# A change to a kernel

A Trainium2 kernel in raw Bass. Each change is traced through the code before it is run; then its result is given, and at the end why.

## The inputs

From the reference program:

~~~python
kernel_name = 'mk_decoder_postln_d1_seqx_r4_2cb7d6'
~~~

The reference program's inputs, by name, type and shape:

~~~text
x: float32 [2, 512, 512]
ctx_2048: float32 [2, 1024, 512]
L0_attn_wq_codes: float32 [512, 2048]
L0_attn_wq_scales: float32 [16, 2048]
L0_attn_bq: float32 [2048]
L0_attn_wk_codes: float32 [512, 2048]
L0_attn_wk_scales: float32 [16, 2048]
L0_attn_bk: float32 [2048]
L0_attn_wv_codes: float32 [512, 2048]
L0_attn_wv_scales: float32 [16, 2048]
L0_attn_bv: float32 [2048]
L0_attn_wo_codes: float32 [2048, 512]
L0_attn_wo_scales: float32 [64, 512]
L0_attn_bo: float32 [512]
L0_xattn_W_qkv: float32 [1536, 512]
L0_xattn_W_o: float32 [512, 512]
L0_xattn_beta_q: float32 []
L0_xattn_beta_k: float32 []
L0_xattn_gate: float32 []
L0_xattn_log_tau: float32 []
L0_ffn_w_gate_up: float32 [4096, 512]
L0_ffn_w_down: float32 [512, 2048]
~~~

## The kernel

This version passes the check below. Parts that the changes do not touch are left out, as marked.

~~~python
from contextlib import ExitStack, nullcontext
import concourse.bass as bass
from concourse import mybir
F32 = mybir.dt.float32
F32R = mybir.dt.float32r
BF16 = mybir.dt.bfloat16
I32 = mybir.dt.int32
ALU = mybir.AluOpType
ACT = mybir.ActivationFunctionType
AX = mybir.AxisListType.X
NB, S, D = 2, 512, 512
NH, HD = 16, 128
# ... lines 13 to 18 left out
NJ = 32
HB = [(2 * p + i, b) for p in range(6) for b in range(2) for i in range(2)]
HB += [(12 + i, b) for b in range(2) for i in range(4)]
WJ = []
for _j, (_h, _b) in enumerate(HB):
    WJ.append(WJ[_j - 2] if _j >= 2 and HB[_j - 2][0] == _h else _j)
AVEND = {(_h // 4, _b): _j for _j, (_h, _b) in enumerate(HB)}
# ... lines 26 to 28 left out
    def up(self, key=0):
        self.n += self.step
        self.value[key] = self.n
        return self.sem, self.step
    def at(self, key=0):
        return self.sem, self.value[key] if self.known else 0
    def settle(self):
        self.n, self.known = 0, True
class Chain:
    def __init__(self, sem, keys):
        self.sem, self.value = sem, {key: n + 1 for n, key in enumerate(keys)}
    def up(self, key):
        return self.sem, 1
    def at(self, key):
        return self.sem, self.value[key]
    def before(self, key):
        return self.sem, self.value[key] - 1
# ... lines 46 to 48 left out
    def wait_ge(self, sem, value):
        if self.reached.get(id(sem), 0) < value:
            self.reached[id(sem)] = value
            self.engine.wait_ge(sem, value)
# ... lines 53 to 60 left out
class Search:
    def __init__(self):
        self.ready, self.done, self.live = set(), set(), {0: [0, 0], 1: [1, 0]}
        self.order = self._order()
    def _order(self):
        made = []
        while self.live:
            for z in sorted(self.live):
                n, s = self.live[z]
# ... lines 70 to 72 left out
                self.live[z][1] += 1
                if s == 15:
                    self.done.add(n)
                    self.live[z] = [n + 2, 0]
                    if n + 2 > 7:
                        del self.live[z]
                    continue
                yield made
                made = []
# ... lines 82 to 87 stand in the diff
            out += next(self.order, [])
        return out
def o_tile(i):
    j, qt = divmod(i, 4)
    return (j // 2 - 1, 2 * (j % 2) + qt - 2) if qt >= 2 and j >= 2 else None
def v_tile(i):
    j, qt = divmod(i, 4)
    u = j % 8
# ... lines 96 to 104 left out
def pieces_at(i):
# ... lines 106 to 109 left out
    if qt in (1, 2) and j + 3 < NJ and WJ[j + 3] == j + 3:
# ... lines 111 to 114 left out
LASTPIECE = [piece for i in range(4 * NJ) for piece in pieces_at(i)][-1]
# ... lines 116 to 119 left out
def low_plan():
    queue = [(-1, ("v", 0, kt)) for kt in range(4)]
    looks, early, late, col, seen, full = {}, {}, {}, {}, {}, []
    for i in range(-1, 4 * NJ):
# ... lines 124 to 145 left out
def ring_plan():
# ... lines 147 to 152 left out
    for i in range(4 * NJ):
        j, qt = divmod(i, 4)
        if qt < 2 and j + 1 < NJ:
            take("qk", j + 1, qt)
        if qt == 0 and j > 0:
            take("av", j - 1)
        if o_tile(i):
            for h in range(2):
                take("o", *o_tile(i), h)
        if v_tile(i):
            take("v", *v_tile(i))
        for key in SUMS_EARLY.get(i, []) + SUMS_LATE.get(i, []):
# ... lines 165 to 171 stand in the diff
            take("x2t", 2 * qt - 1)
        if i in (123, 124):
            take("qx", 2 * (i - 123))
            take("qx", 2 * (i - 123) + 1)
        if i in (125, 126):
            take("xs", i - 125, 0)
            take("xs", i - 125, 1)
    take("av", NJ - 1)
    for tt in range(4):
        for h in range(2):
            take("o", NJ // 2 - 1, tt, h)
    return bank
BANK = ring_plan()
def row_writers(r):
# ... lines 186 to 200 stand in the diff
        P = [top.enter_context(nc.psum_tensor(f"p{i}", [128, 512], F32)) for i in range(8)]
        def sbt(ctx, name, shape, dt=F32):
            return ctx.enter_context(nc.sbuf_tensor(name, shape, dt))
        acc = sbt(top, "acc", [128, 8, 512])
        ident = sbt(top, "ident", [128, 128])
        bqk_t = sbt(top, "bqk_t", [128, 32])
        nms = sbt(top, "nms", [128, 4])
        rs = sbt(top, "rs", [128, 8])
# ... lines 209 to 241 left out
        CB = sbt(ph1, "CB", [128, 512])
        BO = sbt(ph1, "BO", [128, 512])
# ... lines 244 to 267 left out
        OBUF = SX0[:, :].rearrange("p (s c) -> p s c", s=2)
        ONE = SX0[:, :].rearrange("p (s c) -> p s c", s=2)
        bv_f = mv[:, :, :].rearrange("p a b -> p (a b)")
        sr = SX0[:, 0:512].rearrange("p (w c) -> p w c", w=2)
        sx_ = SX0[:, 512:1024].rearrange("p (w c) -> p w c", w=2)
        tiny = st6[:, 0:3, :].rearrange("p a (b c) -> p (a b) c", c=2)
        tinyi = st6[:, 3:6, :].bitcast(I32).rearrange("p a (b c) -> p (a b) c", c=2)
        ref, dif, neq, cm, tmp, cc, rc = (tiny[:, i] for i in range(7))
        mski, k1 = tinyi[:, 0], tinyi[:, 1, 0:1]
# ... lines 277 to 282 stand in the diff
        def hh(n):
            return CN2[:, 0] if n == 2 * NM - 1 else HH[:, n % 2]
        def cols(t, width=128):
            return slice(t * width, (t + 1) * width)
        def quad(ap):
            return ap.rearrange("p (a c) -> p a c", a=4)
        def halves_of(piece):
            kind, n, a = piece
# ... lines 291 to 320 left out
        oproj, oscl = sig("oproj"), sig("oscl")
        rows = [Chain(top.enter_context(nc.semaphore(f"s_row{r}")), row_writers(r)) for r in range(8)]
        bias_sum, borowp, borow = sig("bias_sum"), sig("borowp"), sig("borow")
# ... lines 324 to 343 left out
        def released(q, tt, h):
            return (oscl, (q, tt)) if scaled_by_act(q, tt, h) else (rows[4 * HB[2 * q][1] + tt], (q, h))
        def o_added(n):
            q, tt = divmod(n, 4)
            return rows[4 * HB[2 * q][1] + tt].at((q, 1))
        def sync(e, w):
# ... lines 350 to 362 left out
            def load_piece(piece):
                kind, n, a = piece
                before = in_slot[len(slot) % 4]
# ... lines 366 to 368 left out
                elif kind == "o":
                    k = load_raw(piece, wo[n])
                    ssrc = so[4 * n:4 * n + 4, :].unsqueeze(1).to_broadcast((4, 32, 512))
                else:
                    h = HB[n][0]
# ... lines 374 to 377 left out
                w.wait_ge(*low_done(before).at(before))
# ... lines 379 to 381 left out
            for kt in range(4):
                e.dma_start(acc[:, kt], xT[0][:, cols(kt, 512)]).then_inc(*x_in[kt].up())
            slot["qk", 0, 1], in_slot[1] = 1, ("qk", 0, 1)
            e.dma_start(bqk_t[:, :], bqk).then_inc(*bqk_in.up())
            e.dma_start(CB[:, :], sv[:, 0:512].unsqueeze(1).to_broadcast((16, 8, 512))).then_inc(*sv0_in.up())
            for kt in range(2):
                load_raw(("v", 0, kt), wv[0, kt])
            for a, src, ss in ((0, wq, sq), (1, wk, sk)):
                e.dma_start(ONE[:, a], src[1]).then_inc(*one_in[2 * a].up())
                e.dma_start(BO[:, cols(a)], blocks8(ss, 1)).then_inc(*one_in[2 * a + 1].up())
# ... lines 392 to 395 left out
            for kt in range(4):
                e.dma_start(acc[:, 4 + kt], xT[1][:, cols(kt, 512)]).then_inc(*x_in[4 + kt].up())
            for i in range(4 * NJ):
# ... lines 399 to 412 left out
                if i == 3:
                    for b in range(2):
                        w.wait_ge(*x_hi.at((b, 3)))
                        w.wait_ge(*x_lo.at((b, 3)))
                        e.dma_start(acc[:, 4 * b:4 * b + 4, :], xn[:, 4 * b:4 * b + 4, :]).then_inc(*acc_in[b].up())
                if i == 0:
                    w.wait_ge(*w_hi.at(("qk", 1, 1)))
                    w.wait_ge(*w_lo_p.at(("qk", 1, 1)))
                    e.dma_start(BO[:, :], bo.to_broadcast((128, 512))).then_inc(*bo_in.up())
# ... lines 422 to 458 left out
            for n in range(2, 2 * NM + 1):
# ... lines 460 to 469 left out
                if n == NM:
                    for r in range(4):
                        w.wait_ge(*rows[r].at("ln3"))
                        e.dma_start(out[r], acc[:, r]).then_inc(*stored.up(r))
            for r in range(4, 8):
                w.wait_ge(*rows[r].at("ln3"))
                e.dma_start(out[r], acc[:, r]).then_inc(*stored.up(r))
            w.wait_ge(*stored.at(7))
        def tensor(e, w):
            regs = {n: e.alloc_register("lo_" + n) for n in ("qk", "v", "o")}
            held = {}
            def claim(k, by, key):
# ... lines 482 to 484 left out
                return P[k]
# ... lines 486 to 491 left out
            for _ in range(WARM):
                e.matmul(P[7][:, 0:128], one, one, start=True, stop=True)
            for a in range(2):
                ps = claim(BANK["qk", 0, a], qk_lo, (0, a))
# ... lines 496 to 504 left out
            v_bank = [2, 3, 4, BANK["v", 0, 0, 3]]
            def v_first(kt):
                for tt in range(4):
                    if kt == 0:
                        claim(v_bank[tt], v_lo, (0, 0, tt))
                    ps, c = P[v_bank[tt]][:, :], cols(tt)
# ... lines 511 to 532 left out
            def proj_qk(j, a):
                b, s, piece = HB[j][1], j % 2, ("qk", WJ[j], a)
                wh, wl, xh, xl = WQK[:, s, a, 0], WQK[:, s, a, 1], XT[:, b, 0], XT[:, b, 1]
                branch = HB[j][0] >= 2
# ... lines 537 to 540 left out
                ps = claim(BANK["qk", j, a], qk_lo, (j, a))[:, :]
# ... lines 542 to 554 left out
            def proj_v(g, b, tt):
# ... lines 556 to 561 left out
                ps = claim(BANK["v", g, b, tt], v_lo, (g, b, tt))[:, :]
# ... lines 563 to 577 left out
            def attend(j):
                h, b = HB[j]
# ... lines 580 to 582 left out
                ps = claim(BANK["av", j], ot_lo, j)[:, :]
# ... lines 584 to 590 left out
            def proj_o(q, tt):
                p, c = HB[2 * q][0] // 2, cols(tt)
                if tt == 0:
                    load_flag("o", ("o", p))
                for h in range(2):
# ... lines 596 to 598 left out
                    ps = claim(BANK["o", q, tt, h], *released(q, tt, h))[:, :]
# ... lines 600 to 604 left out
            def add_lows(key):
                n, c = low_size(key), LOWCOL[key] % 4
                w.wait_ge(*low_abs.at(LOWPIECES[key][-1]))
                ps = claim(BANK["sum", key], low_flag, key)
                e.matmul(ps[0:1, 0:n], ones[:, 0:1], mag[:, c, 0:n], start=True, stop=True).then_inc(*low_sum.up(key))
            def row_T(r, ps, by):
                for kt in range(4):
                    m = e.transpose(ps[:, cols(kt)], acc[:, r, cols(kt)], ident[:, :])
                m.then_inc(*by.up(r))
            def q_proj(b, m, k, half=None):
# ... lines 615 to 619 left out
                ps = (claim(k, qx_hi if b else qx_lo_d, (b, m)) if h0 == 0 else P[k])[:, q]
# ... lines 621 to 640 left out
            for i in range(4 * NJ):
                j, qt = divmod(i, 4)
                if qt < 2 and j + 1 < NJ:
# ... lines 644 to 648 left out
                if o_tile(i):
                    proj_o(*o_tile(i))
# ... lines 651 to 653 left out
                    add_lows(key)
                if qt < 3:
                    transposed(i)
                if i + 2 < 4 * NJ:
                    scores(i + 2)
                for key in SUMS_LATE.get(i, []):
                    add_lows(key)
                if i == 4:
# ... lines 662 to 668 stand in the diff
                if j == 30 and qt in (1, 2):
                    for r in (2 * qt - 2, 2 * qt - 1):
                        ps = claim(BANK["x2t", r], x2_lo_d, r)
                        w.wait_ge(*rows[r].at("ln1"))
                        row_T(r, ps, x2p)
                if i in (123, 124):
                    for m in (2 * (i - 123), 2 * (i - 123) + 1):
                        q_proj(0, m, BANK["qx", m])
                if i in (125, 126):
                    for hf in range(2):
                        x_scores(i - 125, hf, BANK["xs", i - 125, hf])
            x_scores(2, 0, 0)
            attend(NJ - 1)
            x_scores(2, 1, 1)
            for tt in range(4):
                proj_o(NJ // 2 - 1, tt)
            x_scores(3, 0, 0)
            def x2_T(r):
                ps = claim(r, x2_hi, r)
                w.wait_ge(*rows[r].at("ln1"))
# ... lines 689 to 709 left out
            def x_values(n, ms, banks, q):
# ... lines 711 to 714 left out
                for m, k in zip(ms, banks):
# ... lines 716 to 718 left out
                    ps, c = P[k][:, q], cols(m)
# ... lines 720 to 723 left out
            def x_out(r, k):
# ... lines 725 to 727 left out
                ps = claim(k, rows[r], "cross")[:, :]
# ... lines 729 to 735 left out
            def x3_T(r, k):
                ps = claim(k, x3_lo, r)
                w.wait_ge(*rows[r].at("ln2"))
                row_T(r, ps, x3p)
            def gate_up(n, banks, half=None):
# ... lines 741 to 743 left out
                for a in range(2):
# ... lines 745 to 747 left out
                    ps = (claim(k, gate if a else silu, n) if h0 == 0 else P[k])[:, c]
# ... lines 749 to 756 left out
            def down(n, tt):
# ... lines 758 to 760 left out
                if m == 0:
                    claim(tt, rows[4 * (n // NM) + tt], "ffn")
                ps, h, d = P[tt][:, :], hh(n), WD[:, n % 3]
# ... lines 764 to 832 left out
        def scalar(e, w):
# ... lines 834 to 837 left out
            def high(piece):
# ... lines 839 to 848 left out
                e.activation(halves_of(piece)[0], src, ACT.Copy).then_inc(*w_hi.up(piece))
            def x_high(b, kt):
                w.wait_ge(*x_in[4 * b + kt].at())
                e.activation(XT[:, b, 0, kt], acc[:, 4 * b + kt], ACT.Copy).then_inc(*x_hi.up((b, kt)))
            def qk_high(j, a):
                h, s = HB[j][0], j % 2
# ... lines 855 to 858 left out
                e.activation(QK[:, s, a, 0], P[BANK["qk", j, a]][:, :], ACT.Identity,
                             bias=bqk_t[:, a * 16 + h:a * 16 + h + 1]).then_inc(*qk_hi.up((j, a)))
            def v_high(g, b, tt):
                k = (2, 3, 4, 7)[tt] if (g, b) == (0, 0) else BANK["v", g, b, tt]
                w.wait_ge(*vproj.at((g, b, tt)))
                e.activation(V[:, b, 0, tt], P[k][:, :], ACT.Copy).then_inc(*v_hi.up((g, b, tt)))
            def exponential(i):
# ... lines 866 to 869 left out
                e.activation(PR[:, i % 2, :], P[i % 2][:, :], ACT.Exp, bias=nms[:, i % 4:i % 4 + 1],
                             scale=ssc[:, 0:1] if HB[j][0] > 1 else SC,
# ... lines 872 to 880 left out
            def low_total(key):
                c, n = LOWCOL[key], low_size(key)
                w.wait_ge(*low_sum.at(key))
                e.activation(fsum[:, 0:n], P[BANK["sum", key]][0:1, 0:n], ACT.Copy,
                             accum_out=flag[:, c:c + 1]).then_inc(*low_flag.up(key))
            def pt_high(i):
                j, qt = divmod(i, 4)
                w.wait_ge(*ptr.at(i))
                e.activation(PT[:, 0, :, cols(qt)], quad(P[2 + i % 2][:, :]), ACT.Copy).then_inc(*pt_hi.up(i))
            def ot_high(j):
                w.wait_ge(*av.at(j))
                e.activation(OT[:, j % 4, 0], P[BANK["av", j]][:, :], ACT.Copy).then_inc(*ot_hi.up(j))
            def o_scale(q, tt):
                j, n = 2 * q + 1, 4 * q + tt
                w.wait_ge(*oproj.at((q, tt, 1)))
                w.wait_ge(*recip.at(j))
                if n >= 2:
# ... lines 898 to 904 stand in the diff
                if table.n:
                    w.wait_ge(table.sem, table.n)
                e.activation(dm[:, 0:1], eps_t[:, 0:1], f).then_inc(*table.up(table.n))
            def ln_std(key, r0, n):
                for r in range(r0, r0 + n):
                    w.wait_ge(*mean.at((key, r)))
                w.wait_ge(*const.at("eps"))
                e.activation(sd[:, r0:r0 + n], mv[:, r0:r0 + n, 1], ACT.Sqrt,
                             bias=eps_t[:, 0:1]).then_inc(*std.up((key, r0)))
            def conv(key, dst):
                k = slot[key]
                w.wait_ge(*raw_in[k].at(key))
                e.activation(dst, RAW[:, k, :], ACT.Copy).then_inc(*c_hi.up(key))
# ... lines 918 to 923 left out
            def conv_ct(b, n):
                if b == 0:
                    w.wait_ge(*proj.at((31, 1)))
                elif n < 4:
                    w.wait_ge(*score.at(127))
                else:
                    w.wait_ge(*av.at(31))
                conv(("ct", b, n), CT[b][:, n // 2, 0, cols(n % 2, 512)])
            made = {"cn": 0}
            def conv_cn(k=1):
                for _ in range(k):
                    n = made["cn"]
                    if n == 32:
                        return
                    made["cn"] += 1
                    if n < 2:
                        w.wait_ge(*pt_lo.at(127))
# ... lines 941 to 947 stand in the diff
                        b = (n - 5) // 16
                        w.wait_ge(*avxp.at((n - 5, 2 * ((n - 5) // 8 % 2) + 1 if b else 3)))
                    conv(("cn", n, 0), cn(n)[:, 0])
            def conv_gu(n):
                if n < 2 * NM:
                    for a in range(2):
                        w.wait_ge(*gup.at((n - 2, 1, 1)) if n > 1 else xsp.at((3, 1)))
                        conv(("gu", n, a), WF[:, 2 * (n % 2) + a, 0])
# ... lines 956 to 961 left out
            def staged(src, dst, free, tag, key, done, taken, low):
                s = stage_n["n"] % 2
                stage_n["n"] += 1
                w.wait_ge(*done.at(key))
# ... lines 966 to 971 left out
                e.activation(quad(buf) if tag == "T" else buf, src, ACT.Copy).then_inc(*taken.up(key))
                stage_free[s] = (low, key)
                return s
            def x2_high(r, direct):
                src, dst = quad(P[BANK["x2t", r] if direct else r][:, :]), X2T[:, 0, :, cols(r % 4)]
# ... lines 977 to 979 left out
                e.activation(dst, src, ACT.Copy).then_inc(*x2_hi.up(r))
            def qx_high(b, m):
                ps = P[4 + m if b else BANK["qx", m]][:, :]
                w.wait_ge(*qxp.at((b, m, 1)))
                w.wait_ge(*av.at(AVEND[3, b]))
                if b:
# ... lines 986 to 989 left out
                    e.activation(SG[:, s, :], ps, ACT.Copy).then_inc(*qx_cp.up((b, m)))
                    stage_free[s] = (qx_lo_p, (b, m))
                e.activation(QX[:, b, 0, m], ps, ACT.Copy).then_inc(*qx_hi.up((b, m)))
            def xs_copy(n, hf, k):
# ... lines 994 to 1001 left out
                e.activation(sx(n)[:, cols(hf, 512)], P[k][:, :], ACT.Copy,
                             scale=cf[:, 7:8]).then_inc(*xs_out.up((n, hf)))
                if hf and n != 1:
                    topk.ready.add(n)
            def search(steps):
                for n, s in steps:
                    if s == 13:
                        w.wait_ge(*top8.at((n, 6)))
                        w.wait_ge(*negmax.at(n))
                        e.activation(WX[n % 2], sx(n), ACT.Exp, bias=nmx[:, n:n + 1]).then_inc(*pexp.up(n))
# ... lines 1012 to 1033 left out
            for i in range(4 * NJ):
                j, qt = divmod(i, 4)
                if qt < 2 and j + 1 < NJ:
# ... lines 1037 to 1041 left out
                if o_tile(i) and scaled_by_act(*o_tile(i), 1):
                    o_scale(*o_tile(i))
# ... lines 1044 to 1051 left out
                if i + 2 < 4 * NJ:
                    exponential(i + 2)
                for piece in LOOKS.get(i, []):
                    look(piece)
                if i:
                    for piece in pieces_at(i - 1):
                        high(piece)
                if i == 16:
# ... lines 1060 to 1066 stand in the diff
                if j in (28, 29) and qt >= 2:
                    conv_xw(0, 2 * (j - 28) + qt - 2)
                if (j, qt) == (29, 3):
                    ln_std(1, 0, 4)
                if j == 30 and qt in (1, 2):
                    for r in (2 * qt - 2, 2 * qt - 1):
                        x2_high(r, True)
                if 122 <= i <= 124:
                    for n in range(3 * (i - 122), min(3 * (i - 121), 8)):
                        conv_ct(0, n)
# ... lines 1077 to 1079 left out
                if i in (125, 126):
                    for hf in range(2):
                        xs_copy(i - 125, hf, BANK["xs", i - 125, hf])
                    search(topk.run(i - 124))
                if i >= 126:
                    for n in (2 * (i - 126), 2 * (i - 126) + 1):
                        conv_ct(1, n)
                if i == 127:
                    topk.ready.add(1)
                    search(topk.run(2))
            xs_copy(2, 0, 0)
            search(topk.run(1))
# ... lines 1092 to 1104 stand in the diff
            x2_high(5, False)
            xs_copy(3, 1, 1)
            search(topk.run(2))
            x2_high(6, False)
            x2_high(7, False)
            act_table(ACT.Exp)
            conv_gu(0)
            search(topk.run(4))
# ... lines 1113 to 1126 left out
            search(topk.until(1))
            def px_high(n, hf, k):
                src = quad(P[k][:, :])
# ... lines 1130 to 1133 left out
                e.activation(dst, src, ACT.Copy).then_inc(*px_hi.up((n, hf)))
            def ox_high(b, ms, banks, q, n):
                for m, k in zip(ms, banks):
                    w.wait_ge(*avxp.at((n, m)))
                    e.activation(OX[:, 0, m, q], P[k][:, q], ACT.Copy).then_inc(*ox_hi.up((b, m, q.stop)))
            def x3_high(r, k):
                w.wait_ge(*x3p.at(r))
                w.wait_ge(*xsp.at((7, 1)))
                e.activation(X3[r // 4][:, 0, :, cols(r % 4)], quad(P[k][:, :]), ACT.Copy).then_inc(*x3_hi.up(r))
            def gate_act(n, banks):
# ... lines 1144 to 1147 left out
                e.activation(HF[:, n % 2, :], P[banks[0]][:, :], ACT.Silu).then_inc(*silu.up(n))
# ... lines 1149 to 1154 left out
                e.activation(hh(n)[:, 0], HF[:, n % 2, :], ACT.Copy).then_inc(*h_hi.up(n))
# ... lines 1156 to 1163 left out
            conv_cn(3)
            for kt in range(8):
                if kt < 3:
                    conv_cn()
                if kt < 7:
                    search(topk.run(2 if kt < 2 or kt > 5 else 1))
            ox_high(0, M4, M4, LEFT, 7)
            conv_cn(2)
# ... lines 1172 to 1182 stand in the diff
            search(topk.run(2))
            ln_std(2, 0, 2)
            for n in range(3):
                conv_wd(n)
            for kt in range(8):
                if kt < 3:
                    conv_cn()
                if kt < 4:
# ... lines 1191 to 1196 left out
            ln_std(2, 2, 2)
# ... lines 1198 to 1206 left out
            def px_pair(n):
                search(topk.until(n))
                for hf in range(2):
                    px_high(n, hf, 6 + hf)
            for n in range(2, 2 * NM + 1):
                if n in (7, 12):
                    px_pair(5 if n == 7 else 7)
                if n == 14:
                    search(topk.until(4))
                    search(topk.until(5))
                    ln_std(2, 4, 2)
# ... lines 1218 to 1233 left out
                if n == 14:
                    search(topk.until(6))
                    search(topk.until(7))
                    ln_std(2, 6, 2)
# ... lines 1238 to 1243 left out
                if n == NM:
                    act_table(ACT.Sqrt)
                    ln_std(3, 0, 4)
# ... lines 1247 to 1251 left out
            def last_apply(tt):
                r = 4 + tt
                w.wait_ge(*last_bias.at(tt))
                e.activation(acc[:, r], acc[:, r], ACT.Identity, bias=nms[:, tt:tt + 1],
                             scale=rstd[:, r:r + 1]).then_inc(*rows[r].up("ln3"))
# ... lines 1257 to 1263 left out
        def vector(e, w):
            topk = Search()
            def multiply(piece):
# ... lines 1267 to 1273 left out
                else:
                    w.wait_ge(*sv0_in.at())
                    e.tensor_tensor(raw, raw, CB[:, :], ALU.mult).then_inc(*mul_d.up(piece))
# ... lines 1277 to 1283 left out
            def x_low(b, kt):
                w.wait_ge(*x_hi.at((b, kt)))
                e.tensor_tensor(XT[:, b, 1, kt], acc[:, 4 * b + kt], XT[:, b, 0, kt],
                                ALU.subtract).then_inc(*x_lo.up((b, kt)))
            def qk_low(j, a):
                h, s = HB[j][0], j % 2
                w.wait_ge(*qk_hi.at((j, a)))
                w.wait_ge(*bqk_in.at())
                e.scalar_tensor_tensor(out=QK[:, s, a, 1], in0=P[BANK["qk", j, a]][:, :],
                                       scalar=bqk_t[:, a * 16 + h:a * 16 + h + 1], in1=QK[:, s, a, 0],
                                       op0=ALU.add, op1=ALU.subtract).then_inc(*qk_lo.up((j, a)))
            def v_low(g, b, tt):
                k = (2, 3, 4, 7)[tt] if (g, b) == (0, 0) else BANK["v", g, b, tt]
                w.wait_ge(*v_hi.at((g, b, tt)))
                e.tensor_tensor(V[:, b, 1, tt], P[k][:, :], V[:, b, 0, tt], ALU.subtract).then_inc(*v_lo.up((g, b, tt)))
            def maximum(i):
# ... lines 1300 to 1302 left out
                e.tensor_scalar(JK[:, :], P[i % 2][:, :], ssc[:, 1:2] if HB[i // 4][0] > 1 else -SC, None,
                                ALU.mult, ALU.min, accum_out=nms[:, i % 4:i % 4 + 1]).then_inc(*smax.up(i))
            def reciprocals(j):
                w.wait_ge(*sexp.at(4 * j + 3))
                if j >= 4 and scaled_by_act(j // 2 - 2, 3, j % 2):
                    w.wait_ge(*oscl.at((j // 2 - 2, 3)))
                e.reciprocal(ri[:, 4 * (j % 4):4 * (j % 4) + 4],
                             rs[:, 4 * (j % 2):4 * (j % 2) + 4]).then_inc(*recip.up(j))
            def pt_low(i):
                j, qt = divmod(i, 4)
                w.wait_ge(*pt_hi.at(i))
                e.tensor_tensor(PT[:, 1, :, cols(qt)], quad(P[2 + i % 2][:, :]), PT[:, 0, :, cols(qt)],
                                ALU.subtract).then_inc(*pt_lo.up(i))
            def ot_low(j):
                w.wait_ge(*ot_hi.at(j))
                e.tensor_tensor(OT[:, j % 4, 1], P[BANK["av", j]][:, :], OT[:, j % 4, 0],
                                ALU.subtract).then_inc(*ot_lo.up(j))
            def o_add(q, tt, h):
                j, r = 2 * q + h, 4 * HB[2 * q][1] + tt
                w.wait_ge(*oproj.at((q, tt, h)))
                w.wait_ge(*recip.at(j))
                w.wait_ge(*rows[r].before((q, h)))
                e.scalar_tensor_tensor(out=acc[:, r], in0=P[BANK["o", q, tt, h]][:, :],
                                       scalar=ri[:, 4 * (j % 4) + tt:4 * (j % 4) + tt + 1], in1=acc[:, r],
                                       op0=ALU.mult, op1=ALU.add).then_inc(*rows[r].up((q, h)))
            def ln_stats(key, rs_, writer):
                for r in rs_:
                    w.wait_ge(*rows[r].at(writer))
                    e.bn_stats(st6[:, r, :], acc[:, r]).then_inc(*stats.up((key, r)))
                for r in rs_:
                    w.wait_ge(*stats.at((key, r)))
                    e.bn_aggr(mv[:, r, :], st6[:, r, :]).then_inc(*mean.up((key, r)))
            def ln_rstd(key, r0, n):
                w.wait_ge(*std.at((key, r0)))
                e.reciprocal(rstd[:, r0:r0 + n], sd[:, r0:r0 + n]).then_inc(*rstds.up((key, r0)))
            def ln_apply(key, r, r0):
                w.wait_ge(*rstds.at((key, r0)))
                e.tensor_scalar(acc[:, r], acc[:, r], mv[:, r, 0:1], rstd[:, r:r + 1],
                                ALU.subtract, ALU.mult).then_inc(*rows[r].up(f"ln{key}"))
            def search(steps):
                for n, s in steps:
                    z, src = n % 2, sx(n) if s < 2 else WX[n % 2]
                    m = m8[:, z, :]
                    if s == 0 or s < 13:
                        if s < 2:
                            w.wait_ge(*xs_out.at((n, 1)))
                            if n > 1:
                                w.wait_ge(*pmask.at(n - 2))
                            elif n:
                                w.wait_ge(*oproj.at((14, 3, 1)))
                            else:
                                w.wait_ge(*mul_p.at(LASTPIECE))
                    if s < 13 and s % 2 == 0:
                        r = s // 2
                        if r:
                            w.wait_ge(*repl.at((n, r - 1)))
                            w.wait_ge(*negmax.at(n))
                        e.max(m, src).then_inc(*top8.up((n, r)))
                        if r == 0:
                            w.wait_ge(*top8.at((n, 0)))
                            e.tensor_scalar(nmx[:, n:n + 1], m[:, 0:1], -1.0, None,
                                            ALU.mult).then_inc(*negmax.up(n))
                    elif s < 13:
                        r = s // 2
                        w.wait_ge(*top8.at((n, r)))
                        e.match_replace(WX[z], m, src, -3.0e38).then_inc(*repl.up((n, r)))
                    elif s == 14:
                        w.wait_ge(*pexp.at(n))
                        e.scalar_tensor_tensor(out=sx(n), in0=sx(n), scalar=m[:, 5:6], in1=WX[z], op0=ALU.is_ge,
                                               op1=ALU.mult, accum_out=rsx[:, n:n + 1]).then_inc(*pmask.up(n))
                    elif s == 15:
                        w.wait_ge(*pmask.at(n))
                        e.reciprocal(rix[:, n:n + 1], rsx[:, n:n + 1]).then_inc(*prec.up(n))
# ... lines 1376 to 1393 left out
            def factor(i):
# ... lines 1395 to 1408 left out
                if i == 4:
                    w.wait_ge(*factorp.at())
                    e.tensor_scalar(neq, P[BANK["factor",]][:, 0:2], 0.0, None, ALU.is_gt).then_inc(*factor_d.up("neq"))
                    w.wait_ge(*factor_d.at("neq"))
                    e.tensor_scalar(mski, neq, 8388607.0, -8388608.0, ALU.mult, ALU.add).then_inc(*factor_d.up("mask"))
# ... lines 1414 to 1418 left out
                if i == 7:
# ... lines 1420 to 1424 left out
                    e.tensor_scalar(tmp, cm, -1.0, 1.0, ALU.mult, ALU.add).then_inc(*factor_d.up("t1"))
                if i == 8:
# ... lines 1427 to 1429 left out
                    e.tensor_tensor(cc, tmp, cm, ALU.add).then_inc(*factor_d.up("cc"))
# ... lines 1431 to 1442 left out
            def coefficients():
                w.wait_ge(*coef_a.at(0))
                e.tensor_scalar(cf[:, 2:3], cf[:, 0:1], 1.0, None, ALU.add).then_inc(*coef_d.up("a"))
# ... lines 1446 to 1448 left out
                e.tensor_scalar(cf[:, 4:5], cf[:, 3:4], -1.0, 1.0, ALU.mult, ALU.add).then_inc(*coef_d.up("c"))
                e.tensor_scalar(cf[:, 5:6], cf[:, 3:4], sc_t[:, 2:3], None, ALU.mult).then_inc(*coef_d.up("d"))
                w.wait_ge(*coef_d.at("d"))
                e.scalar_tensor_tensor(out=cf[:, 6:7], in0=cf[:, 4:5], scalar=sc_t[:, 3:4], in1=cf[:, 5:6],
                                       op0=ALU.mult, op1=ALU.add).then_inc(*coef_d.up("e"))
# ... lines 1454 to 1457 left out
            def x2_low(r):
                w.wait_ge(*x2_hi.at(r))
                c = cols(r % 4)
                e.tensor_tensor(X2T[:, 1, :, c], quad(P[BANK["x2t", r]][:, :]), X2T[:, 0, :, c],
                                ALU.subtract).then_inc(*x2_lo_d.up(r))
            def qx_low(m):
                w.wait_ge(*qx_hi.at((0, m)))
                e.tensor_tensor(QX[:, 0, 1, m], P[BANK["qx", m]][:, :], QX[:, 0, 0, m],
                                ALU.subtract).then_inc(*qx_lo_d.up((0, m)))
            def value_bias(piece):
# ... lines 1468 to 1470 left out
                if h == 0:
                    w.wait_ge(*small_in.at("bv"))
                    e.tensor_scalar(CB[:, :], raw, bv_f[:, 0:1], None, ALU.mult).then_inc(*bias_sum.up(0))
                else:
                    w.wait_ge(*bias_sum.at(h - 1))
                    e.scalar_tensor_tensor(out=CB[:, :], in0=raw, scalar=bv_f[:, h:h + 1], in1=CB[:, :],
                                           op0=ALU.mult, op1=ALU.add).then_inc(*bias_sum.up(h))
            for i in range(4 * NJ):
# ... lines 1479 to 1481 left out
                if o_tile(i):
                    o_add(*o_tile(i), 0)
                if i + 2 < 4 * NJ:
                    maximum(i + 2)
                if qt < 2 and j + 1 < NJ:
# ... lines 1487 to 1491 left out
                if o_tile(i) and not scaled_by_act(*o_tile(i), 1):
                    o_add(*o_tile(i), 1)
# ... lines 1494 to 1508 left out
                if (j, qt) == (29, 1):
                    ln_stats(1, [0, 1], row_writers(0)[-6])
                if (j, qt) == (29, 3):
                    ln_stats(1, [2, 3], row_writers(2)[-6])
                    ln_rstd(1, 0, 4)
                if j == 30 and qt < 2:
                    for r in (2 * qt, 2 * qt + 1):
                        ln_apply(1, r, 0)
# ... lines 1517 to 1521 left out
                        qx_low(m)
                if i in (125, 126):
                    topk.ready.add(0)
                    search(topk.run(i - 124))
                if i == 127:
                    topk.ready.add(1)
                    search(topk.run(2))
            search(topk.run(1))
# ... lines 1530 to 1551 stand in the diff
            search(topk.run(8))
            search(topk.run(2))
            search(topk.run(2))
            topk.ready.add(4)
            search(topk.run(2))
            search(topk.run(2))
            topk.ready.add(5)
            search(topk.run(2))
            search(topk.until(1))
            search(topk.run(2))
            topk.ready.add(6)
            search(topk.run(2))
            search(topk.run(2))
            topk.ready.add(7)
# ... lines 1566 to 1568 left out
            def ox_low(b, ms, banks, q):
                for m, k in zip(ms, banks):
                    w.wait_ge(*ox_hi.at((b, m, q.stop)))
                    e.tensor_tensor(OX[:, 1, m, q], P[k][:, q], OX[:, 0, m, q],
                                    ALU.subtract).then_inc(*ox_lo.up((b, m, q.stop)))
            def cross_add(r, k):
                w.wait_ge(*wop.at(r))
                w.wait_ge(*rows[r].before("cross"))
                w.wait_ge(*prec.at(r))
                e.scalar_tensor_tensor(out=acc[:, r], in0=P[k][:, :], scalar=rix[:, r:r + 1], in1=acc[:, r],
                                       op0=ALU.mult, op1=ALU.add).then_inc(*rows[r].up("cross"))
            def ln2(r, steps=0):
                ln_stats(2, [r, r + 1], "cross")
                search(topk.run(steps))
                ln_rstd(2, r, 2)
                ln_apply(2, r, r)
                ln_apply(2, r + 1, r)
            def x3_low(r, k):
                c = cols(r % 4)
                w.wait_ge(*x3_hi.at(r))
                e.tensor_tensor(X3[r // 4][:, 1, :, c], quad(P[k][:, :]), X3[r // 4][:, 0, :, c],
                                ALU.subtract).then_inc(*x3_lo.up(r))
            def gate_mul(n, banks):
# ... lines 1592 to 1594 left out
                e.tensor_tensor(hf, P[banks[1]][:, :], hf, ALU.mult).then_inc(*gate.up(n))
                w.wait_ge(*h_hi.at(n))
                if 2 <= n < 2 * NM - 1:
                    w.wait_ge(*downp.at((n - 2, 3)))
                e.tensor_tensor(hh(n)[:, 1], hf, hh(n)[:, 0], ALU.subtract).then_inc(*h_lo.up(n))
            ALL, LEFT, RIGHT, M4 = slice(0, 512), slice(0, 256), slice(256, 512), range(4)
            ox_low(0, M4, M4, LEFT)
            search(topk.run(2))
            search(topk.until(0))
            cross_add(0, 4)
# ... lines 1605 to 1612 stand in the diff
                e.tensor_tensor(PX[:, 1, 4 * hf:4 * hf + 4, c], quad(P[6 + hf][:, :]),
                                PX[:, 0, 4 * hf:4 * hf + 4, c], ALU.subtract).then_inc(*px_lo_d.up((3, hf)))
            ln2(0, 2)
            for kt in range(8):
                if kt < 4:
                    search(topk.run(1))
                if kt in (4, 5):
                    x3_low(kt - 4, 2 + kt)
# ... lines 1621 to 1630 left out
            for n in range(2, 2 * NM + 1):
                if n in (7, 12):
                    search(topk.until(5 if n == 7 else 7))
                if n == 14:
                    search(topk.until(4))
                    cross_add(4, 6)
                    search(topk.until(5))
# ... lines 1638 to 1644 left out
                if n in (6, 11):
                    search(topk.until(4 if n == 6 else 6))
# ... lines 1647 to 1651 left out
                if n == 14:
                    search(topk.until(6))
                    cross_add(6, 6)
                    search(topk.until(7))
# ... lines 1656 to 1661 left out
                if n == NM:
                    for tt in range(4):
                        w.wait_ge(*downp.at((NM - 1, tt)))
                        w.wait_ge(*rows[tt].before("ffn"))
                        e.tensor_tensor(acc[:, tt], P[tt][:, :], acc[:, tt], ALU.add).then_inc(*rows[tt].up("ffn"))
                    ln_stats(3, range(4), "ffn")
                    ln_rstd(3, 0, 4)
                    for r in range(4):
                        ln_apply(3, r, 0)
            def last_row(tt):
                r = 4 + tt
                w.wait_ge(*downp.at((2 * NM - 1, tt)))
                w.wait_ge(*rows[r].before("ffn"))
                e.tensor_tensor(acc[:, r], P[tt][:, :], acc[:, r], ALU.add).then_inc(*rows[r].up("ffn"))
            def last_stats(tt):
                r = 4 + tt
                w.wait_ge(*rows[r].at("ffn"))
                e.bn_stats(st6[:, r, :], acc[:, r]).then_inc(*stats.up((3, r)))
                w.wait_ge(*stats.at((3, r)))
                e.bn_aggr(mv[:, r, :], st6[:, r, :]).then_inc(*mean.up((3, r)))
            def last_rstd(tt):
# ... lines 1683 to 1689 left out
                else:
                    e.tensor_scalar(acc[:, r], acc[:, r], mv[:, r, 0:1], rstd[:, r:r + 1],
                                    ALU.subtract, ALU.mult).then_inc(*rows[r].up("ln3"))
# ... lines 1693 to 1704 left out
        def gpsimd(e, w):
            def multiply(piece):
                kind, n, a = piece
                if piece[:2] == ("qk", 1):
                    raw, scales = ONE[:, a], BO[:, cols(a)]
                    w.wait_ge(*one_in[2 * a].at())
                    w.wait_ge(*one_in[2 * a + 1].at())
                elif piece == ("qk", 0, 1):
# ... lines 1713 to 1715 left out
                elif piece[:2] == ("v", 0):
                    raw, scales = RAW[:, slot[piece], :], CB[:, :]
# ... lines 1718 to 1736 left out
                    w.wait_ge(*oproj.at((2 * (n // 2 - 2) + 1, 3, 1)))
                hi, lo = halves_of(piece)
                e.tensor_tensor(lo, raw, hi, ALU.subtract).then_inc(*w_lo_p.up(piece))
            def add_bias(r, which):
                if which == "bo1":
                    w.wait_ge(*acc_in[r // 4].at())
                    w.wait_ge(*bo_in.at())
                else:
# ... lines 1745 to 1750 stand in the diff
            def conv_xw(a, kt):
                if a == 0:
                    w.wait_ge(*vproj.at((3, 1, 3)))
                else:
                    w.wait_ge(*qxp.at((1, 3, 1)))
                conv(("xw", a, kt), XW[:, 0, kt], XW[:, 1, kt])
            def conv_ct(b, n):
                c = cols(n % 2, 512)
                if b == 0:
                    w.wait_ge(*proj.at((31, 1)))
                elif n < 4:
                    w.wait_ge(*score.at(127))
                else:
                    w.wait_ge(*av.at(31))
                conv(("ct", b, n), CT[b][:, n // 2, 0, c], CT[b][:, n // 2, 1, c])
            made = {"cn": 0, "stage": 0}
            def conv_cn(k=1):
                for _ in range(k):
# ... lines 1769 to 1774 left out
                    elif n < 5:
# ... lines 1776 to 1789 left out
            def staged_low(hi, lo, done, by, key, four):
                buf = SG[:, made["stage"] % 2, :]
                made["stage"] += 1
                w.wait_ge(*done.at(key))
# ... lines 1794 to 1807 left out
            multiply(("qk", 0, 1))
            multiply(("v", 0, 0))
            multiply(("v", 0, 2))
            multiply(("v", 0, 3))
            multiply(("qk", 1, 0))
            multiply(("qk", 1, 1))
            low(("qk", 1, 0))
            low(("qk", 1, 1))
# ... lines 1816 to 1827 stand in the diff
                            low(piece)
                for piece in pieces_at(i):
# ... lines 1830 to 1837 stand in the diff
                    for n in range(3 * (i - 122), min(3 * (i - 121), 8)):
                        conv_ct(0, n)
# ... lines 1840 to 1845 stand in the diff
                x2_low(r)
            conv_gu(0)
            for m in range(4):
                staged_low(QX[:, 1, 0, m], QX[:, 1, 1, m], qx_hi, qx_lo_p, (1, m), False)
            conv_gu(1)
            conv_cn(2)
            for kt in range(4):
                conv_xw(1, kt)
# ... lines 1854 to 1902 left out
def kernel(**inputs):
# ... lines 1904 to 1910 left out
    def rows(w):
# ... lines 1912 to 1916 left out
    arrays = {
# ... lines 1918 to 1927 left out
        "xwq": rows(a["L0_xattn_W_qkv"][:512].T), "xwo": rows(a["L0_xattn_W_o"].T),
# ... lines 1929 to 1946 left out
~~~

## The check

Each version is built for the chip and then run in the instruction-level simulator with its race detector on. The run must end, and the outputs must be finite and agree with the reference within bounds. A version can fail by a data race, a semaphore race, a deadlock, NaN or inf, wrong values, a read of memory that it has not written, or a refusal by the build. The simulator fills memory that was never written with NaN and refuses most reads of bytes that still belong to an earlier tile.

## Change 1, to the kernel above

~~~diff
--- before.py
+++ after.py
@@ -82,6 +82,15 @@
         yield made
     def run(self, k):
         return [x for _ in range(k) for x in next(self.order, [])]
+    def alone(self, n):
+        z = n % 2
+        assert self.live[z][0] == n
+        out = [(n, s) for s in range(self.live[z][1], 16)]
+        self.done.add(n)
+        self.live[z] = [n + 2, 0]
+        if n + 2 > 7:
+            del self.live[z]
+        return out
     def until(self, n):
         out = []
         while n not in self.done:
@@ -165,7 +174,7 @@
             take("sum", key)
         if i == 4:
             take("factor")
-        if i == 114:
+        if i == 110:
             take("borow")
         if j == 30 and qt in (1, 2):
             take("x2t", 2 * qt - 2)
@@ -186,15 +195,13 @@
     b, tt = divmod(r, 4)
     qs = [2 * p + b for p in range(6)]
     out = ["bo1"] + [(q, h) for q in qs for h in range(2)]
-    if b == 0 and tt < 2:
-        out += [(12, 0), (12, 1), (13, 0), (13, 1), "bo2"]
-    elif b == 0:
+    if b == 0:
         out += [(12, 0), (12, 1), "bo2", (13, 0), (13, 1)]
     else:
         out += ["bo2", (14, 0), (14, 1), (15, 0), (15, 1)]
     return out + ["ln1", "cross", "ln2", "ffn", "ln3"]
 def scaled_by_act(q, tt, h):
-    return h == 1 and (q < 13 or q == 13 and tt < 2)
+    return h == 1 and not (q == 13 and tt >= 2)
 def decoder_layer(nc, xT, xn, wq, sq, wk, sk, wv, sv, wo, so, bqk, bv, bo,
                   xwq, xwo, ctxT, ctxn, scal, wg, wu, wd, rq, rk, out):
     with ExitStack() as top:
@@ -277,6 +284,8 @@
         refi, cmi = ref.bitcast(I32), cm.bitcast(I32)
         def sx(n):
             return (SX0[:, :], SCLW[:, 1, :])[n] if n < 2 else SX[:, n - 1, :]
+        def scaled_at(n):
+            return OBUF[:, n % 2] if n < 54 else (CB, BO)[n % 2][:, :]
         def cn(n):
             s = n % 5
             return CN[:, s] if s < 2 else CN2[:, s - 2]
@@ -662,7 +671,7 @@
                     ps = claim(BANK["factor",], factor_d, "neq")
                     w.wait_ge(*factor_d.at(("dif", 1)))
                     e.matmul(ps[:, 0:2], one, dif, start=True, stop=True).then_inc(*factorp.up())
-                if i == 114:
+                if i == 110:
                     ps = claim(BANK["borow",], borow, 0)
                     w.wait_ge(*bias_sum.at(NH - 1))
                     e.matmul(ps[:, :], one, CB[:, :], start=True, stop=True).then_inc(*borowp.up())
@@ -898,7 +907,10 @@
                     w.wait_ge(*o_added(n - 2))
                 for a in range(2):
                     w.wait_ge(*masked_in[a].at())
-                e.activation(OBUF[:, n % 2], P[BANK["o", q, tt, 1]][:, :], ACT.Copy,
+                if n >= 54:
+                    w.wait_ge(*borowp.at())
+                    w.wait_ge(*rows[7].at("bo2"))
+                e.activation(scaled_at(n), P[BANK["o", q, tt, 1]][:, :], ACT.Copy,
                              scale=ri[:, 4 * (j % 4) + tt:4 * (j % 4) + tt + 1]).then_inc(*oscl.up((q, tt)))
             def act_table(f):
                 w.wait_ge(*const.at("eps"))
@@ -941,7 +953,7 @@
                         w.wait_ge(*sexp.at(127))
                         w.wait_ge(*ptr.at(127))
                         w.wait_ge(*borowp.at())
-                        w.wait_ge(*rows[7].at("bo2"))
+                        w.wait_ge(*rows[7].at((15, 1)))
                     elif n < 5:
                         w.wait_ge(*xsp.at((7, 1)))
                     else:
@@ -1060,7 +1072,7 @@
                     w.wait_ge(*small_in.at("scal"))
                     e.activation(cf[:, 0:1], sc_t[:, 0:1], ACT.Exp, scale=-1.0).then_inc(*coef_a.up(0))
                     e.activation(cf[:, 1:2], sc_t[:, 1:2], ACT.Exp).then_inc(*coef_a.up(1))
-                if i == 114:
+                if i == 110:
                     w.wait_ge(*borowp.at())
                     w.wait_ge(*rows[7].at("bo1"))
                     e.activation(BO[:, :], P[BANK["borow",]][:, :], ACT.Copy).then_inc(*borow.up())
@@ -1092,13 +1104,14 @@
             ot_high(NJ - 1)
             xs_copy(2, 1, 1)
             search(topk.run(1))
-            for n in range(4, 8):
-                conv_ct(1, n)
-            search(topk.run(3))
+            for tt in range(4):
+                o_scale(NJ // 2 - 1, tt)
+                conv_ct(1, 4 + tt)
             act_table(ACT.Sqrt)
             ln_std(1, 4, 2)
+            search(topk.run(3))
+            ln_std(1, 6, 2)
             search(topk.run(1))
-            ln_std(1, 6, 2)
             xs_copy(3, 0, 0)
             search(topk.run(1))
             x2_high(4, False)
@@ -1172,11 +1185,11 @@
             search(topk.run(4))
             search(topk.until(0))
             search(topk.until(1))
-            search(topk.until(2))
+            search(topk.alone(2))
             for hf in range(2):
                 px_high(2, hf, 6 + hf)
             conv_cn()
-            search(topk.until(3))
+            search(topk.alone(3))
             for hf in range(2):
                 px_high(3, hf, 6 + hf)
             conv_cn(2)
@@ -1530,22 +1543,19 @@
             topk.ready.add(2)
             search(topk.run(1))
             ot_low(NJ - 1)
-            search(topk.run(3))
+            search(topk.run(1))
             for tt in range(4):
                 o_add(NJ // 2 - 1, tt, 0)
-                o_add(NJ // 2 - 1, tt, 1)
-                if tt == 1:
-                    ln_stats(1, [4, 5], (15, 1))
-                    ln_rstd(1, 4, 2)
-                elif tt == 2:
-                    ln_apply(1, 4, 4)
-                    ln_apply(1, 5, 4)
+            ln_stats(1, [4, 5], (15, 1))
             ln_stats(1, [6, 7], (15, 1))
+            ln_rstd(1, 4, 2)
+            ln_apply(1, 4, 4)
+            ln_apply(1, 5, 4)
             search(topk.run(1))
             ln_rstd(1, 6, 2)
             ln_apply(1, 6, 6)
             ln_apply(1, 7, 6)
-            search(topk.run(1))
+            search(topk.run(3))
             topk.ready.add(3)
             search(topk.run(2))
             search(topk.run(4))
@@ -1605,8 +1615,8 @@
             search(topk.run(2))
             search(topk.until(1))
             cross_add(1, 5)
-            search(topk.until(2))
-            search(topk.until(3))
+            search(topk.alone(2))
+            search(topk.alone(3))
             for hf in range(2):
                 c = cols(3)
                 w.wait_ge(*px_hi.at((3, hf)))
@@ -1745,6 +1755,11 @@
                     w.wait_ge(*borow.at())
                     w.wait_ge(*rows[r].before("bo2"))
                 e.tensor_tensor(acc[:, r], acc[:, r], BO[:, :], ALU.add).then_inc(*rows[r].up(which))
+            def add_scaled(q, tt):
+                r = 4 * HB[2 * q][1] + tt
+                w.wait_ge(*oscl.at((q, tt)))
+                w.wait_ge(*rows[r].before((q, 1)))
+                e.tensor_tensor(acc[:, r], scaled_at(4 * q + tt), acc[:, r], ALU.add).then_inc(*rows[r].up((q, 1)))
             def conv(key, hi, lo):
                 w.wait_ge(*c_hi.at(key))
                 e.tensor_tensor(lo, RAW[:, slot[key], :], hi, ALU.subtract).then_inc(*c_lo.up(key))
@@ -1816,12 +1831,7 @@
             for i in range(4 * NJ):
                 j, qt = divmod(i, 4)
                 if o_tile(i) and scaled_by_act(*o_tile(i), 1):
-                    q, tt = o_tile(i)
-                    r = 4 * HB[2 * q][1] + tt
-                    w.wait_ge(*oscl.at((q, tt)))
-                    w.wait_ge(*rows[r].before((q, 1)))
-                    e.tensor_tensor(acc[:, r], OBUF[:, (4 * q + tt) % 2], acc[:, r],
-                                    ALU.add).then_inc(*rows[r].up((q, 1)))
+                    add_scaled(*o_tile(i))
                 if i >= 2:
                     for piece in pieces_at(i - 2):
                         if piece[0] != "v":
@@ -1830,8 +1840,8 @@
                     multiply(piece)
                 if j in (1, 3):
                     add_bias(2 * (j - 1) + qt, "bo1")
-                if 115 <= i <= 122:
-                    add_bias(i - 115, "bo2")
+                if 111 <= i <= 118:
+                    add_bias((4, 0, 1, 2, 3, 5, 6, 7)[i - 111], "bo2")
                 if j in (28, 29) and qt >= 2:
                     conv_xw(0, 2 * (j - 28) + qt - 2)
                 if 122 <= i <= 124:
@@ -1840,6 +1850,8 @@
                 if i >= 126:
                     for n in (2 * (i - 126), 2 * (i - 126) + 1):
                         conv_ct(1, n)
+            for tt in range(4):
+                add_scaled(NJ // 2 - 1, tt)
             for n in range(4, 8):
                 conv_ct(1, n)
             for r in range(4, 8):
~~~

### Trace

1. The hunks, in order.
   - `Search.alone(n)` is added: the remaining steps of one search, without the other lane.
   - `take("borow")` moves from 114 to 110; the matmul and the ACT copy into `BO` follow.
   - `row_writers`: rows 0 and 1 now have `"bo2"` before (13,0).
   - `scaled_by_act` adds q = 14 and 15.
   - `scaled_at`: `OBUF` below n = 54, then `CB`/`BO`.
   - `o_scale` gains two waits for n >= 54; `conv_cn` for n < 2 waits rows[7] at (15,1).
   - The ACT and Vector tails are reordered, and `until(2)`, `until(3)` become `alone`.
   - GpSimd gets `add_scaled`, bo2 at i = 111..118 in order 4,0,1,2,3,5,6,7, and a tail loop for q = 15.

2. Row chains. `o_tile` puts q = 12 at i = 106, 107, 110, 111; q = 13 at 114, 115, 118, 119; q = 14 at 122, 123, 126, 127. GpSimd does row 4 bo2 at 111, row 0 at 112, row 1 at 113, row 2 at 114, row 3 at 115, rows 5 to 7 at 116 to 118. Row 3 needs (12,1), which GpSimd adds at 111. Row 0's (13,0) comes from Vector at 114, after the bo2 at 112. Row 4 needs only (11,1), from i = 98. Each semaphore counts one chain, and each (q, h) and bo2 writer waits `before`. No producer lies behind its consumer.

3. Could the `borow` matmul at 110 wait forever on `bias_sum.at(NH - 1)`? If Vector reached `value_bias` for h = 15 at trip 111 or later, its earlier `maximum(113)` would need `scores(113)`, which TensorE issues only after this matmul. The lines of `pieces_at` that place the o pieces, and the Vector call, are left out. A bound is visible: `proj_o(13, 0)` at i = 114 needs `load_flag("o", ("o", 7))`, hence both low halves (GpSimd runs `pieces_at(i - 2)`), their sums and `low_total` beforehand. The last o piece is therefore placed several trips before 114, near 109 at the latest. That fits `value_bias` by 110, though it does not prove it.

4. PSUM placement. `ring_plan` takes `borow` after both sums of trip 110; TensorE also claims it after `SUMS_LATE`. Readers use `BANK["borow",]`, so the shifted rotation stays consistent. ACT releases it at 110 after `exponential(112)`, which needs scores issued before the matmul. The BO write waits rows[7] at "bo1", the last bo1 on GpSimd. This closes.

5. `scaled_at` hazards. Used n are 56..63, since q = 13, tt 2 and 3 stay on Vector. n = 56 writes `CB`: its last reader, the borow matmul, is covered by `borowp.at()`. n = 57 writes `BO`: its bo2 readers end with row 7 on GpSimd, which is still last, and `rows[7].at("bo2")` is waited. n = 58 reuses CB after `o_added(56)`, rows[4] at (14,1). n = 60 waits rows[6] at (14,1), n = 63 waits rows[5] at (15,1). Both slots are guarded at distance two.

6. Is `CB`/`BO` overwritten by the later-phase CN while q = 15 still uses it? `conv_cn` for n < 2 now waits rows[7] at (15,1), the final `add_scaled`. Each Q7 core takes its share in program order, so this completion covers row 6's read of CB too. The low half follows `c_hi`. Whether another later tensor overlays CB or BO is in omitted allocation lines; the only printed guard of that kind is this one.

7. `OBUF` aliases SX0, read by search 0. The last OBUF user is n = 53 as before, and q = 14, 15 stay out of SX0. `ri`: j = 31 overwrites the slot of j = 27, whose ACT readers are still q = 13, tt 0 and 1, as before. q = 14, 15 slots have no later writer.

8. `ln_stats(1, [0, 1], row_writers(0)[-6])`: the list ends with five names, so [-6] is now (13,1), the true last writer. Row 1 gets it from GpSimd at 115; Vector reads at 117. `mv` aliases `bv_f`, whose last use moved earlier.

9. The tail as a loop. ACT: `o_scale(15,0)`, ct 4, `o_scale(15,1)`, ct 5, `o_scale(15,2)`. The last waits rows[4] at (15,1), from GpSimd, which waits Vector's `o_add(15,0,0)` after `ot_low(31)`; all precede Vector's `ln_stats`. GpSimd runs four `add_scaled` before its ct 4..7, while ACT needs those raws loaded: by the four-slot rotation their slots are freed by earlier pieces such as ct 0..3, finished in the loop. TensorE's `proj_o(15, tt)` claims now release through `oscl` by way of `released`, the same count ACT raises. No cycle appears. ACT's `ln_std(1, 4, 2)` and `ln_std(1, 6, 2)` wait only on `mean`, produced in that order.

10. Search counts. From adding 2 to adding 3, Vector runs 1+1+1+3 = 6 groups (old 1+3+1+1). ACT runs 1+3+1+1 = 6. These match. No step 13 falls here: about 12 groups over two searches reaches about step 7.

11. `alone(2)` needs `self.live[0][0] == 2`. About 30 groups finish searches 0 and 1 (step 15 shares a group). Printed Vector runs come to somewhat under 50 with omissions, so 2 and 3 are under way, and `until(1)` has finished 1. The suspended generator reads `self.live` afresh, so lane 0 resumes at [4, 0]. Both engines call 2 then 3. Vector's step 14 waits `pexp(2)`; ACT raises it before `px_high`. Step 0 of 4 still waits `pmask(2)`. The assertion holds as far as the printed counts show.

12. Operands: `add_scaled` is an SBUF fp32 add on GpSimd; ACT reads PSUM and writes SBUF, all [128, 512]. These are legal.

13. Forecast: the riskiest access is the CB/BO staging, closed by `borowp`, `rows[7].at("bo2")`, `o_added(n - 2)` and `rows[7].at((15, 1))`. The remaining doubt is a deadlock through `bias_sum` at trip 110, which the q = 13 weight deadline makes unlikely. A pass is expected.

Verdict before the run: it passes the check (chance of passing: 77 in 100).

### Result

The version passed the check. It also gave the right result on a Trainium2 chip.

## Why change 1 passed

A near version deadlocked:

~~~text
DeadlockException: Deadlock detected!
simulate(): machine quiescent with 21 timeline(s) still parked — deadlock:
  core 0 I-10862: parked on SemWait { wait: SyncWait { sync_type: semaphore, id: 169, ant_name: Some("s_row7"), wait_mode: sem_ge_imm, wait_value: Some(14), wait_reg: None }, receive_overhead_ns: 8 }
  core 0 I-12254: parked on SemWait { wait: SyncWait { sync_type: semaphore, id: 161, ant_name: Some("s_oscl"), wait_mode: sem_ge_imm, wait_value: Some(55), wait_reg: None }, receive_overhead_ns: 8 }
[cut]
~~~

From that version to this one:

~~~diff
--- before.py
+++ after.py
@@ -175,5 +175,5 @@
         if i == 4:
             take("factor")
-        if i == 114:
+        if i == 110:
             take("borow")
         if j == 30 and qt in (1, 2):
@@ -196,7 +196,5 @@
     qs = [2 * p + b for p in range(6)]
     out = ["bo1"] + [(q, h) for q in qs for h in range(2)]
-    if b == 0 and tt < 2:
-        out += [(12, 0), (12, 1), (13, 0), (13, 1), "bo2"]
-    elif b == 0:
+    if b == 0:
         out += [(12, 0), (12, 1), "bo2", (13, 0), (13, 1)]
     else:
@@ -674,5 +672,5 @@
                     w.wait_ge(*factor_d.at(("dif", 1)))
                     e.matmul(ps[:, 0:2], one, dif, start=True, stop=True).then_inc(*factorp.up())
-                if i == 114:
+                if i == 110:
                     ps = claim(BANK["borow",], borow, 0)
                     w.wait_ge(*bias_sum.at(NH - 1))
@@ -1075,5 +1073,5 @@
                     e.activation(cf[:, 0:1], sc_t[:, 0:1], ACT.Exp, scale=-1.0).then_inc(*coef_a.up(0))
                     e.activation(cf[:, 1:2], sc_t[:, 1:2], ACT.Exp).then_inc(*coef_a.up(1))
-                if i == 114:
+                if i == 110:
                     w.wait_ge(*borowp.at())
                     w.wait_ge(*rows[7].at("bo1"))
@@ -1843,6 +1841,6 @@
                 if j in (1, 3):
                     add_bias(2 * (j - 1) + qt, "bo1")
-                if 115 <= i <= 122:
-                    add_bias(i - 115, "bo2")
+                if 111 <= i <= 118:
+                    add_bias((4, 0, 1, 2, 3, 5, 6, 7)[i - 111], "bo2")
                 if j in (28, 29) and qt >= 2:
                     conv_xw(0, 2 * (j - 28) + qt - 2)
~~~

The new wait `w.wait_ge(*rows[7].at("bo2"))` in `o_scale` is the easiest place to break. ACT first meets it at trip 122, for n = 56. It protects `BO`, whose last bo2 reader is row 7. It must therefore be met by a GpSimd instruction that does not come after GpSimd's own wait on that same scaling.

Row 7's chain counts bo1 as 1 and twelve (q, h) writers up to 13, so bo2 is 14. `oscl` counts 52 for q = 0 to 12, two more for q = 13, so (14, 0) is 55. These are the message's two values: s_row7 >= 14 is likely ACT's wait, and s_oscl >= 55 likely GpSimd's in `add_scaled(14, 0)`.

In the near version `add_bias(i - 115, "bo2")` put row 7 at trip 122, after `add_scaled` at the top of that trip. Each side waited for the other. This version does row 7 at trip 118, four trips earlier. That needs the bias row ready by 111, hence `borow` at 110 in three places. It also needs row 0 (112) and row 1 (113) to take bo2 before (13, 0), hence `row_writers`.

The rule comes from the code and the message: a wait may not depend on a later instruction of a queue that is blocked on the waiter.

The trace in hindsight. The forecast was right. Step 2 decided it, with rows 5 to 7 at 116 to 118 and q = 14 from 122. Step 5 quoted the row 7 wait only as a hazard guard, and no step set ACT's wait beside `add_scaled(14, 0)`, the cycle that the near version died of.

False: step 8, "whose last use moved earlier". No hunk moves `value_bias`; what moved is the `borow` matmul, from 114 to 110. Also false, though harmless: step 9, "wait only on `mean`"; `ln_std` also waits `const.at("eps")`.

Steps 3 and 11 rested on left-out lines: the placement of the o pieces and the search counts. Step 6 left the other overlays of `CB` and `BO` open, and step 9 guessed at the raw slots. The pass settles for this program that `bias_sum` arrives by trip 110, that `alone` finds its search live, and that the raw slots make no cycle.

To carry over. When a staging buffer is reused behind a new cross-engine wait, find the instruction that raises the awaited count and check that, on its own queue, it precedes every wait on the result of the waiting instruction.
